# A change to a kernel

A Trainium2 kernel in Tile for eight cores. Each change is traced through the code before it is run; then its result is given, and at the end why.

## The inputs

From the reference program:

~~~python
kernel_name = 'mk_recurrent_d1_jaxref_r4_28ca3b'
~~~

The reference program's inputs, by name, type and shape, before any split over the cores:

~~~text
L0_attn_input_tensor: bfloat16 [2, 4096, 256]
L0_attn_Wx: bfloat16 [512, 256]
L0_attn_Wz: bfloat16 [512, 256]
L0_attn_conv_w: bfloat16 [512, 1, 4]
L0_attn_conv_b: bfloat16 [512]
L0_attn_Wb: bfloat16 [512, 512]
L0_attn_Wc: bfloat16 [512, 512]
L0_attn_Wdt: bfloat16 [8, 512]
L0_attn_b_dt: bfloat16 [8]
L0_attn_log_a: bfloat16 [8]
L0_attn_d_param: bfloat16 [8]
L0_attn_gn_w: bfloat16 [512]
L0_attn_gn_b: bfloat16 [512]
L0_attn_Wout: bfloat16 [256, 512]
L0_ffn_Wr: bfloat16 [256, 8]
L0_ffn_br: bfloat16 [8]
L0_ffn_W_up: bfloat16 [4, 256, 682]
L0_ffn_b_up: bfloat16 [4, 682]
L0_ffn_W_down: bfloat16 [8, 682, 256]
L0_ffn_b_down: bfloat16 [8, 256]
~~~

## The kernel

This version passes the check below.

~~~python
import ml_dtypes
import numpy as np
import concourse.bass as bass
from concourse import mybir
BF = mybir.dt.bfloat16
F32 = mybir.dt.float32
I32 = mybir.dt.int32
ALU = mybir.AluOpType
ACT = mybir.ActivationFunctionType
AX = mybir.AxisListType.X
ET = mybir.EngineType
R = 8
T = 1024
C = 8
D = 256
F = 682
NG = 4
E = 8
CAP = 64
KTOP = 1024
GROUPS = [list(range(8))]
FT = [(i * 128, min(128, F - i * 128)) for i in range(6)]
def input_shard_spec():
    return {}
def _consts():
    k = np.arange(128)
    ident = np.eye(128)
    tri = (k[:, None] <= k[None, :])
    strict = (k[:, None] > k[None, :])
    ones = np.ones((128, 128))
    blk = (k[:, None] // 64 == k[None, :] // 64)
    iota = np.broadcast_to(k[None, :], (128, 128))
    neg = np.where(k[:, None] > k[None, :], -1e30, 0.0)
    return np.concatenate([ident, tri, strict, ones, blk, iota, neg], axis=1).astype(ml_dtypes.bfloat16)
def _flags():
    out = np.zeros((8, 16), np.float32)
    for r in range(8):
        out[r, 0] = float(r % 4 != 0)
        for q in range(8):
            out[r, 1 + q] = float(q // 4 == r // 4)
        for q in range(3):
            out[r, 9 + q] = float(q < r % 4)
    return out
def kernel(tc, ins, outs):
    nc = tc.nc
    ins = {k: a[:] for k, a in ins.items()}
    out = outs[0][:]
    v, s, g, pe = nc.vector, nc.scalar, nc.gpsimd, nc.tensor
    x = ins["L0_attn_input_tensor"].rearrange("b l d -> (b l) d")
    cst_d = nc.inline_tensor(_consts(), name="kconsts")
    flg_d = nc.inline_tensor(_flags(), name="kflags")
    pid = nc.sync.partition_id()
    pidv = nc.vector.partition_id()
    with (
        tc.sbuf_pool(name="w", bufs=1) as W,
        tc.sbuf_pool(name="t2", bufs=2) as P2,
        tc.psum_pool(name="pb", bufs=2) as PB,
        tc.psum_pool(name="pm", bufs=3) as PM,
        tc.psum_pool(name="pq", bufs=1) as PQ,
        tc.manual_schedule(engines={ET.PE, ET.Activation, ET.DVE}),
    ):
        def big(dt=F32):
            return PB.tile([128, 1024], dt, name="big", tag="big")
        def md(shape, dt=F32):
            return PM.tile(shape, dt, name="md", tag="md")
        def bc(ap, shape):
            return ap.to_broadcast(shape)
        xt = W.tile([128, C, D], BF, name="xt")
        xh = W.tile([3, D], BF, name="xh")
        cst = W.tile([128, 7, 128], BF, name="cst")
        flg = W.tile([128, 16], F32, name="flg")
        s.preload_act_table_set("natural_log_exp_and_others")
        for i in range(4):
            nc.sync.dma_start(out=xt[:, 2 * i:2 * i + 2],
                              in_=x[bass.ds(pid * T + 256 * i, 256), :].rearrange("(c p) d -> p c d", p=128))
        nc.scalar.dma_start(out=cst[:], in_=cst_d[:, :].rearrange("p (a b) -> p a b", a=7))
        ident, tri, strict, ones, blk, iota, neg = (cst[:, i, :] for i in range(7))
        def loadw(name, t, p, q):
            w = W.tile([128, t, p], BF, name=name, tag=name)
            q.dma_start(out=w[:], in_=ins["L0_attn_" + name].rearrange("(t p) d -> p t d", p=128))
            return w
        wr = W.tile([128, 2, 8], BF, name="wr")
        nc.scalar.dma_start(out=wr[:], in_=ins["L0_ffn_Wr"].rearrange("(t p) e -> p t e", p=128))
        def brd(key, n):
            t = W.tile([128, n], BF, name="b_" + key)
            nc.sync.dma_start(out=t[:], in_=ins[key].unsqueeze(0).to_broadcast([128, n]))
            return t
        Wx = loadw("Wx", 4, 256, nc.scalar)
        nc.sync.dma_start(out=xh[:], in_=x[bass.ds(((pid + 7) % 8) * T + (T - 3), 3), :])
        nc.sync.dma_start(out=flg[:], in_=flg_d[bass.ds(pid, 1), :].to_broadcast([128, 16]))
        br_b = brd("L0_ffn_br", 8)
        cw = W.tile([128, 4, 4], BF, name="cw")
        nc.sync.dma_start(out=cw[:], in_=ins["L0_attn_conv_w"].rearrange("(t p) o k -> p t (o k)", p=128))
        vec = W.tile([12, 128], BF, name="vec")
        for i, key in enumerate(("conv_b", "gn_w", "gn_b")):
            nc.sync.dma_start(out=vec[4 * i:4 * i + 4, :], in_=ins["L0_attn_" + key].rearrange("(t p) -> t p", p=128))
        Wb = loadw("Wb", 4, 512, nc.sync)
        Wc = loadw("Wc", 4, 512, nc.sync)
        Wdt = W.tile([8, 512], BF, name="Wdt")
        nc.sync.dma_start(out=Wdt[:], in_=ins["L0_attn_Wdt"])
        bdt_b = brd("L0_attn_b_dt", 8)
        la_b = brd("L0_attn_log_a", 8)
        dp_b = brd("L0_attn_d_param", 8)
        Wz = loadw("Wz", 4, 256, nc.sync)
        Wo = W.tile([128, 2, 512], BF, name="Wo")
        nc.sync.dma_start(out=Wo[:], in_=ins["L0_attn_Wout"].rearrange("(t p) d -> p t d", p=128))
        bup = W.tile([4, F], BF, name="bup")
        nc.sync.dma_start(out=bup[:], in_=ins["L0_ffn_b_up"])
        Wu = W.tile([128, NG, 2, F], BF, name="Wu")
        for gi in range(NG):
            nc.sync.dma_start(out=Wu[:, gi], in_=ins["L0_ffn_W_up"][gi].rearrange("(t p) f -> p t f", p=128))
        Wd = W.tile([128, NG, 6, 2, D], BF, name="Wd", tag="Wd")
        for e in range(E):
            src = ins["L0_ffn_W_down"][e]
            nc.sync.dma_start(out=Wd[:, e // 2, 0:5, e % 2, :], in_=src[0:640].rearrange("(t p) d -> p t d", p=128))
            nc.sync.dma_start(out=Wd[0:42, e // 2, 5, e % 2, :], in_=src[640:682])
        nc.sync.dma_start(out=Wd[42:43, :, 5], in_=ins["L0_ffn_b_down"].rearrange("(g a) d -> g a d", a=2).unsqueeze(0))
        eps = W.tile([128, 1], F32, name="eps")
        v.memset(eps[:], 1e-5)
        def rsqrt(dst, var):
            s.activation(out=dst, in_=var, func=ACT.Ln, bias=eps[0:dst.shape[0], :])
            s.activation(out=dst, in_=dst, func=ACT.Exp, scale=-0.5)
        st = W.tile([128, C, 6], F32, name="st")
        mv = W.tile([128, C, 2], F32, name="mv")
        rstd = W.tile([128, C], F32, name="rstd")
        xn = W.tile([128, C, D], BF, name="xn")
        xT = W.tile([128, 2, T], BF, name="xT", tag="xT")
        xnT = W.tile([128, 2, T + 3], BF, name="xnT")
        pk = [big(BF), big(BF)]
        for c in range(C):
            for k in range(2):
                pe.transpose(pk[k][:, c * 128:(c + 1) * 128], xt[:, c, k * 128:(k + 1) * 128], ident)
            v.bn_stats(out=st[:, c], in_=xt[:, c])
            v.bn_aggr(out=mv[:, c], in_=st[:, c])
        for k in range(2):
            s.copy(out=xT[:, k], in_=pk[k][:])
        rsqrt(rstd[:], mv[:, :, 1])
        sth = W.tile([3, 6], F32, name="sth")
        mvh = W.tile([3, 2], F32, name="mvh")
        rsh = W.tile([3, 1], F32, name="rsh")
        xnh = W.tile([3, D], BF, name="xnh")
        v.bn_stats(out=sth[:], in_=xh[:])
        v.bn_aggr(out=mvh[:], in_=sth[:])
        rsqrt(rsh[:], mvh[:, 1:2])
        pr = md([128, C, 8])
        for c in range(C):
            for k in range(2):
                pe.matmul(pr[:, c], lhsT=xT[:, k, c * 128:(c + 1) * 128], rhs=wr[:, k], start=k == 0, stop=k == 1)
        pcs = md([128, 8])
        for k in range(2):
            pe.matmul(pcs[:], lhsT=ones, rhs=wr[:, k], start=k == 0, stop=k == 1)
        csum = W.tile([128, 8], F32, name="csum")
        v.tensor_copy(out=csum[:], in_=pcs[:])
        lg = W.tile([128, C, 8], F32, name="lg")
        lt = W.tile([128, C, 8], F32, name="lt")
        v.tensor_tensor(out=lt[:], in0=bc(mv[:, :, 0:1], [128, C, 8]), in1=bc(csum[:].unsqueeze(1), [128, C, 8]), op=ALU.mult)
        v.tensor_tensor(out=lg[:], in0=pr[:], in1=lt[:], op=ALU.subtract)
        v.tensor_tensor(out=lg[:], in0=lg[:], in1=bc(rstd[:].unsqueeze(2), [128, C, 8]), op=ALU.mult)
        v.tensor_tensor(out=lg[:], in0=lg[:], in1=bc(br_b[:].unsqueeze(1), [128, C, 8]), op=ALU.add)
        mx = W.tile([128, C], F32, name="mx")
        v.tensor_reduce(out=mx[:], in_=lg[:], axis=AX, op=ALU.max)
        v.tensor_tensor(out=lg[:], in0=lg[:], in1=bc(mx[:].unsqueeze(2), [128, C, 8]), op=ALU.subtract)
        s.activation(out=lg[:], in_=lg[:], func=ACT.Exp)
        sx = W.tile([128, C], F32, name="sx")
        for c in range(C):
            v.tensor_scalar(out=xn[:, c], in0=xt[:, c], scalar1=mv[:, c, 0:1], scalar2=rstd[:, c:c + 1],
                            op0=ALU.subtract, op1=ALU.mult)
        v.tensor_reduce(out=sx[:], in_=lg[:], axis=AX, op=ALU.add)
        v.reciprocal(out=sx[:], in_=sx[:])
        sc = W.tile([128, E, C], F32, name="sc")
        v.tensor_tensor(out=sc[:], in0=lg[:].rearrange("p c e -> p e c"),
                        in1=bc(sx[:].unsqueeze(1), [128, E, C]), op=ALU.mult)
        rs = W.tile([128, R, C], F32, name="rs")
        with tc.collective(replica_groups=GROUPS, shared_outs=[rs[:]], sems=1, stream="a") as cc:
            n = cc.remote_dma_broadcast_einops(rs[:], sc[:], remote_sem=cc.sems[0], rearrange="R p S f -> S p R f")
            cc.wait_inc(cc.sems[0], n, acquire=[rs[:]])
        v.tensor_scalar(out=rsh[:], in0=rsh[:], scalar1=flg[0:3, 0:1], scalar2=None, op0=ALU.mult)
        v.tensor_scalar(out=xnh[:], in0=xh[:], scalar1=mvh[:, 0:1], scalar2=rsh[:], op0=ALU.subtract, op1=ALU.mult)
        def copy(eng, dst, src):
            (s.copy if eng is s else eng.tensor_copy)(out=dst, in_=src)
        def transw(name, w, nt, kt, eng):
            o = W.tile([128, kt, nt * 128], BF, name=name + "T", tag={"Wo": "diag", "Wc": "xT"}.get(name, name + "T"))
            per = 1024 // (nt * 128)
            for k0 in range(0, kt, per):
                p = big(BF)
                for kk in range(per):
                    for t in range(nt):
                        pe.transpose(p[:, (kk * nt + t) * 128:(kk * nt + t + 1) * 128],
                                     w[:, t, (k0 + kk) * 128:(k0 + kk + 1) * 128], ident)
                copy(eng, o[:, k0:k0 + per].rearrange("p a b -> p (a b)"), p[:])
            return o
        WxT = transw("Wx", Wx, 4, 2, s)
        vecT = W.tile([128, 12], F32, name="vecT")
        p = md([128, 12], BF)
        pe.transpose(p[:], vec[:], ident[0:12, 0:12])
        s.copy(out=vecT[:], in_=p[:])
        cwf = W.tile([128, 16], F32, name="cwf")
        s.copy(out=cwf[:], in_=cw[:].rearrange("p t k -> p (t k)"))
        diag = W.tile([128, 16, 128], BF, name="diag")
        for i in range(16):
            g.tensor_scalar(out=diag[:, i], in0=ident, scalar1=cwf[:, i:i + 1], scalar2=None, op0=ALU.mult)
        for k in range(2):
            p = big(BF)
            for c in range(C):
                pe.transpose(p[:, c * 128:(c + 1) * 128], xn[:, c, k * 128:(k + 1) * 128], ident)
            v.tensor_copy(out=xnT[:, k, 3:3 + T], in_=p[:])
        p = md([128, 2, 4], BF)
        for k in range(2):
            pe.transpose(p[:, k, 0:3], xnh[:, k * 128:(k + 1) * 128], ident[0:3, 0:3])
        v.tensor_copy(out=xnT[:, :, 0:3], in_=p[:, :, 0:3])
        onesf = W.tile([128, 128], F32, name="onesf")
        v.memset(onesf[:], 1.0)
        cand = W.tile([128, 1], I32, name="cand")
        v.memset(cand[:], 1 << 29)
        junk = W.tile([128, R * C], BF, name="junk")
        rsf = rs[:].rearrange("p r c -> p (r c)")
        srch = {"b": 30, "cand": cand, "cnt": None}
        def compare():
            cnt = P2.tile([128, 1], F32, name="cnt")
            v.tensor_scalar(out=junk[:], in0=rsf, scalar1=srch["cand"][:].bitcast(F32), scalar2=0.0, op0=ALU.is_ge,
                            op1=ALU.add, accum_out=cnt[:])
            srch["cnt"] = cnt
        def tick():
            if srch["b"] < 0:
                return
            if srch["b"] == 30:
                compare()
                srch["b"] = 29
                return
            b = srch["b"]
            pc = PQ.tile([128, 1], F32, name="pc")
            pe.matmul(pc[:], lhsT=onesf[:], rhs=srch["cnt"][:], start=True, stop=True)
            m = P2.tile([128, 1], I32, name="m")
            v.tensor_scalar(out=m[:], in0=pc[:], scalar1=float(KTOP), scalar2=float(1 << b), op0=ALU.is_lt, op1=ALU.mult)
            nb = (1 << (b - 1)) if b else 0
            c2 = W.tile([128, 1], I32, name="cand%d" % b)
            v.scalar_tensor_tensor(out=c2[:], in0=m[:], scalar=nb, in1=srch["cand"][:], op0=ALU.bitwise_or, op1=ALU.bitwise_xor)
            srch["cand"] = c2
            srch["b"] = b - 1
            if b:
                compare()
        xp = W.tile([128, 4, T + 3], BF, name="xp", tag="xp")
        ph = md([128, 4, 4])
        for t in range(4):
            for k in range(2):
                pe.matmul(ph[:, t, 0:3], lhsT=WxT[:, k, t * 128:(t + 1) * 128], rhs=xnT[:, k, 0:3], start=k == 0, stop=k == 1)
        v.tensor_copy(out=xp[:, :, 0:3], in_=ph[:, :, 0:3])
        for t in range(4):
            p = big()
            for k in range(2):
                for n in range(2):
                    pe.matmul(p[:, n * 512:(n + 1) * 512], lhsT=WxT[:, k, t * 128:(t + 1) * 128],
                              rhs=xnT[:, k, 3 + n * 512:3 + (n + 1) * 512], start=k == 0, stop=k == 1)
            copy(v if t % 2 == 0 else s, xp[:, t, 3:], p[:])
        WbT = transw("Wb", Wb, 4, 4, s)
        xc = W.tile([128, 4, T], BF, name="xc")
        for t in range(4):
            p = big()
            for k in range(4):
                for n in range(2):
                    pe.matmul(p[:, n * 512:(n + 1) * 512], lhsT=diag[:, t * 4 + k],
                              rhs=xp[:, t, n * 512 + k:n * 512 + k + 512], start=k == 0, stop=k == 3)
            s.activation(out=xc[:, t], in_=p[:], func=ACT.Silu, bias=vecT[:, t:t + 1])
            tick()
        WdtT = W.tile([128, 4, 8], BF, name="WdtT")
        p = md([128, 4, 8], BF)
        for k in range(4):
            pe.transpose(p[:, k], Wdt[:, k * 128:(k + 1) * 128], ident[0:8, 0:8])
        v.tensor_copy(out=WdtT[:], in_=p[:])
        WcT = transw("Wc", Wc, 4, 4, v)
        tick()
        s.preload_act_table_set("natural_log_exp_and_others")
        pd = md([128, C, 8])
        for c in range(C):
            for k in range(4):
                pe.matmul(pd[:, c], lhsT=xc[:, k, c * 128:(c + 1) * 128], rhs=WdtT[:, k], start=k == 0, stop=k == 3)
        dr = W.tile([128, C, 8], F32, name="dr")
        v.tensor_tensor(out=dr[:], in0=pd[:], in1=bc(bdt_b[:].unsqueeze(1), [128, C, 8]), op=ALU.add)
        da = W.tile([128, C, 8], F32, name="da")
        s.activation(out=da[:], in_=dr[:], func=ACT.Abs)
        s.activation(out=da[:], in_=da[:], func=ACT.Exp, scale=-1.0)
        s.activation(out=da[:], in_=da[:], func=ACT.Ln, bias=1.0)
        ea = W.tile([128, 8], F32, name="ea")
        s.activation(out=ea[:], in_=la_b[:], func=ACT.Exp)
        BT = W.tile([128, 4, T], BF, name="BT", tag="BT")
        CT = W.tile([128, 4, T], BF, name="CT", tag="CT")
        def proj(wt, dst, t, eng):
            p = big()
            for k in range(4):
                for n in range(2):
                    pe.matmul(p[:, n * 512:(n + 1) * 512], lhsT=wt[:, k, t * 128:(t + 1) * 128],
                              rhs=xc[:, k, n * 512:(n + 1) * 512], start=k == 0, stop=k == 3)
            copy(eng, dst[:, t], p[:])
        proj(WbT, BT, 0, s)
        tick()
        dt_ = W.tile([128, C, 8], F32, name="dt_")
        v.scalar_tensor_tensor(out=dt_[:].rearrange("p c h -> p (c h)"), in0=dr[:].rearrange("p c h -> p (c h)"), scalar=0.0,
                               in1=da[:].rearrange("p c h -> p (c h)"), op0=ALU.max, op1=ALU.add)
        adt = W.tile([128, C, 8], BF, name="adt")
        v.scalar_tensor_tensor(out=adt[:], in0=dt_[:], scalar=-1.0, in1=bc(ea[:].unsqueeze(1), [128, C, 8]),
                               op0=ALU.mult, op1=ALU.mult)
        prem = md([128, 2, C * 8])
        for i, m_ in enumerate((strict, tri)):
            pe.matmul(prem[:, i], lhsT=m_, rhs=adt[:].rearrange("p c h -> p (c h)"), start=True, stop=True)
        wd = W.tile([128, C, 8], F32, name="wd")
        wdb = W.tile([128, C, 8], F32, name="wdb")
        ebias = W.tile([128, C, 8], F32, name="ebias")
        v.tensor_scalar(out=ebias[:], in0=dt_[:], scalar1=1e-37, scalar2=None, op0=ALU.max)
        s.activation(out=ebias[:], in_=ebias[:], func=ACT.Ln)
        s.activation(out=wd[:].rearrange("p c h -> p (c h)"), in_=prem[:, 0], func=ACT.Exp)
        v.tensor_tensor(out=ebias[:].rearrange("p c h -> p (c h)"), in0=ebias[:].rearrange("p c h -> p (c h)"), in1=prem[:, 1], op=ALU.subtract)
        v.tensor_tensor(out=wdb[:], in0=wd[:], in1=dt_[:], op=ALU.mult)
        proj(WbT, BT, 1, v)
        tick()
        proj(WbT, BT, 2, s)
        tick()
        proj(WbT, BT, 3, v)
        tick()
        proj(WcT, CT, 0, s)
        tick()
        ecum = W.tile([128, 4, T], BF, name="ecum", tag="ecum")
        ctot = W.tile([128, 4, C], F32, name="ctot")
        for t in range(4):
            p = big()
            for c in range(C):
                for o in (0, 64):
                    pe.matmul(p[o:o + 64, c * 128:(c + 1) * 128], lhsT=bc(adt[:, c, 2 * t + o // 64:2 * t + o // 64 + 1], [128, 64]),
                              rhs=tri, start=True, stop=True)
            s.activation(out=ecum[:, t], in_=p[:], func=ACT.Exp)
            v.tensor_copy(out=ctot[:, t], in_=p[:].rearrange("p (c i) -> p c i", c=C)[:, :, 127])
            tick()
            if t < 3:
                proj(WcT, CT, t + 1, (v, s, v)[t])
                tick()
        estart = W.tile([128, 4, C + 1], F32, name="estart")
        v.memset(estart[:, :, 0], 0.0)
        for c in range(C):
            v.tensor_tensor(out=estart[:, :, c + 1], in0=estart[:, :, c], in1=ctot[:, :, c], op=ALU.add)
        s.activation(out=estart[:], in_=estart[:], func=ACT.Exp)
        dch = W.tile([128, 4, C], F32, name="dch")
        s.activation(out=dch[:], in_=ctot[:], func=ACT.Exp)
        Cl = ecum
        for t in range(4):
            v.tensor_tensor(out=Cl[:, t], in0=CT[:, t], in1=ecum[:, t], op=ALU.mult)
        tick()
        dsel = W.tile([128, 4], F32, name="dsel")
        dpv = dp_b[:].rearrange("p (t a) -> p a t", a=2)
        v.tensor_copy(out=dsel[0:64], in_=dpv[0:64, 0])
        v.tensor_copy(out=dsel[64:128], in_=dpv[64:128, 1])
        dgd = W.tile([128, 4, 128], BF, name="dgd")
        for t in range(4):
            v.tensor_scalar(out=dgd[:, t], in0=ident, scalar1=dsel[:, t:t + 1], scalar2=None, op0=ALU.mult)
        tick()
        ysb = W.tile([128, 4, T], BF, name="ysb")
        Cg = W.tile([128, 4, T], BF, name="Cg", tag="xp")
        st_ = {"S": None, "Sb": None}
        ctxs = {}
        ems = {}
        def ssd_st(c):
            cs = slice(c * 128, (c + 1) * 128)
            p = big()
            for h in range(8):
                t, o = h // 2, (h % 2) * 64
                pe.matmul(p[:, o * 8 + t * 128:o * 8 + (t + 1) * 128], lhsT=BT[o:o + 64, t, cs], rhs=CT[o:o + 64, t, cs],
                          start=True, stop=True)
            Em = ems[c]
            v.tensor_tensor(out=Em[:].rearrange("p a b -> p (a b)"), in0=p[:], in1=Em[:].rearrange("p a b -> p (a b)"), op=ALU.mult)
        def ssd_tr(c):
            cs = slice(c * 128, (c + 1) * 128)
            p = md([128, 1024], BF)
            for t in range(4):
                pe.transpose(p[:, t * 128:(t + 1) * 128], xc[:, t, cs], ident)
                pe.transpose(p[:, 512 + t * 128:512 + (t + 1) * 128], BT[:, t, cs], ident)
            Xt = P2.tile([128, 8, 64], BF, name="Xt")
            Bt = P2.tile([128, 8, 64], BF, name="Bt")
            s.copy(out=Xt[:].rearrange("p h q -> p (h q)"), in_=p[:, 0:512])
            v.tensor_tensor(out=Bt[:], in0=p[:, 512:].rearrange("p (h q) -> p h q", h=8),
                            in1=bc(wdb[:, c].unsqueeze(2), [128, 8, 64]), op=ALU.mult)
            ctxs[c] = (Xt, Bt)
        def ssd_front(c):
            cs = slice(c * 128, (c + 1) * 128)
            p = big()
            Em = P2.tile([128, 8, 128], BF, name="Em")
            for o in range(2):
                pe.matmul(p[:, o * 512:(o + 1) * 512], lhsT=ident, rhs=bc(neg.unsqueeze(1), [128, 4, 128]), start=True, stop=False)
                for t in range(4):
                    pe.matmul(p[:, (o * 4 + t) * 128:(o * 4 + t + 1) * 128], lhsT=bc(adt[:, c, 2 * t + o:2 * t + o + 1], [128, 128]), rhs=tri,
                              start=False, stop=t == 3)
            for o in range(2):
                for t in range(4):
                    sl = o * 4 + t
                    s.activation(out=Em[:, sl], in_=p[:, sl * 128:(sl + 1) * 128], func=ACT.Exp, bias=ebias[:, c, 2 * t + o:2 * t + o + 1])
            ems[c] = Em
        def ssd_back(c):
            cs = slice(c * 128, (c + 1) * 128)
            Em, (Xt, Bt) = ems[c], ctxs[c]
            S, Sb = st_["S"], st_["Sb"]
            pt = md([128, 4, 64])
            for h in range(8):
                t, o = h // 2, (h % 2) * 64
                pe.matmul(pt[o:o + 64, t], lhsT=Bt[:, h], rhs=Xt[:, h], start=True, stop=True)
            S2 = P2.tile([128, 4, 64], F32, name="S2")
            if c == 0:
                v.tensor_copy(out=S2[:], in_=pt[:])
            else:
                v.tensor_tensor(out=S2[:], in0=S[:], in1=bc(dch[:, :, c:c + 1], [128, 4, 64]), op=ALU.mult)
                v.tensor_tensor(out=S2[:], in0=S2[:], in1=pt[:], op=ALU.add)
            st_["S"] = S2
            py = md([128, 4, 128])
            for t in range(4):
                pe.matmul(py[:, t], lhsT=dgd[:, t], rhs=xc[:, t, cs], start=t == 0, stop=False)
            if c:
                for h in range(8):
                    t, o = h // 2, (h % 2) * 64
                    pe.matmul(py[o:o + 64, t], lhsT=Sb[o:o + 64, t], rhs=Cl[o:o + 64, t, cs], start=False, stop=False)
            for h in range(8):
                t, o = h // 2, (h % 2) * 64
                pe.matmul(py[o:o + 64, t], lhsT=Xt[:, h], rhs=Em[:, (h % 2) * 4 + t], start=False, stop=h >= 6)
            s.copy(out=ysb[:, :, cs], in_=py[:])
            if c < C - 1:
                Sb = P2.tile([128, 4, 64], BF, name="Sb")
                g.tensor_copy(out=Sb[:], in_=S2[:])
                st_["Sb"] = Sb
            g.tensor_tensor(out=Cg[:, :, cs], in0=Cl[:, :, cs], in1=bc(estart[:, :, c:c + 1], [128, 4, 128]), op=ALU.mult)
        ssd_tr(0)
        ssd_front(0)
        for c in range(C):
            if c + 1 < C:
                ssd_tr(c + 1)
            ssd_st(c)
            tick()
            if c + 1 < C:
                ssd_front(c + 1)
            ssd_back(c)
            tick()
        while srch["b"] >= 0:
            tick()
        thr = W.tile([128, R, 1], F32, name="thr")
        thm = W.tile([128, 1], F32, name="thm")
        mine = W.tile([128, 260], F32, name="mine")
        v.tensor_copy(out=mine[:, 0:256].rearrange("p (t n) -> p t n", t=4), in_=st_["S"][:])
        v.tensor_copy(out=mine[:, 256:260], in_=estart[:, :, C])
        v.tensor_copy(out=thm[:], in_=srch["cand"][:].bitcast(F32))
        every = W.tile([128, R, 260], F32, name="every", tag="CT")
        with tc.collective(replica_groups=GROUPS, shared_outs=[every[:], thr[:]], sems=2, stream="a") as cc:
            n1 = cc.remote_dma_broadcast_einops(thr[:], thm[:], remote_sem=cc.sems[1], repeat="R p f -> S p R f")
            n0 = cc.remote_dma_broadcast_einops(every[:], mine[:], remote_sem=cc.sems[0], repeat="R p f -> S p R f")
            cc.wait_inc(cc.sems[1], n1, acquire=[thr[:]])
            cc.wait_inc(cc.sems[0], n0, acquire=[every[:]])
        WzT = transw("Wz", Wz, 4, 2, s)
        WoT = transw("Wo", Wo, 2, 4, v)
        bupT = W.tile([128, 6, NG], F32, name="bupT")
        p = md([128, 6, NG], BF)
        for m_, (f0, fn) in enumerate(FT):
            pe.transpose(p[0:fn, m_], bup[:, f0:f0 + fn], ident[0:4, 0:4])
        v.tensor_copy(out=bupT[:, 0:5], in_=p[:, 0:5])
        v.tensor_copy(out=bupT[0:42, 5], in_=p[0:42, 5])
        sz = W.tile([128, 4, T], BF, name="sz")
        for t in range(4):
            p = big()
            for k in range(2):
                for n_ in range(2):
                    pe.matmul(p[:, n_ * 512:(n_ + 1) * 512], lhsT=WzT[:, k, t * 128:(t + 1) * 128],
                              rhs=xnT[:, k, 3 + n_ * 512:3 + (n_ + 1) * 512], start=k == 0, stop=k == 1)
            s.activation(out=sz[:, t], in_=p[:], func=ACT.Silu)
        msk = W.tile([128, C, E], F32, name="msk")
        gmb = W.tile([128, C, E], BF, name="gmb")
        gm = W.tile([128, C, E], F32, name="gm")
        mb = W.tile([128, C, E], BF, name="mb")
        scv = sc[:].rearrange("p e c -> p c e")
        v.tensor_tensor(out=msk[:], in0=scv, in1=bc(thr[:].rearrange("p r o -> p o r"), [128, C, E]), op=ALU.is_ge)
        v.tensor_copy(out=mb[:], in_=msk[:])
        v.tensor_tensor(out=gm[:], in0=msk[:], in1=scv, op=ALU.mult)
        v.tensor_copy(out=gmb[:], in_=gm[:])
        pp = md([128, C, E])
        pt = md([128, 4, E])
        mbv = mb[:].rearrange("p (b a) e -> p a b e", a=2)
        ppv = pp[:].rearrange("p (b a) e -> p a b e", a=2)
        pe.matmul(pp[:], lhsT=tri, rhs=mb[:], start=True, stop=False)
        pe.matmul(ppv[:, 1], lhsT=ones, rhs=mbv[:, 0], start=False, stop=True)
        pe.matmul(pt[:], lhsT=ones, rhs=mbv[:, 0], start=True, stop=False)
        pe.matmul(pt[:], lhsT=ones, rhs=mbv[:, 1], start=False, stop=True)
        pos = W.tile([128, C, E], F32, name="pos")
        posb = W.tile([128, C, E], BF, name="posb")
        v.tensor_tensor(out=pos[:], in0=pp[:], in1=msk[:], op=ALU.mult)
        v.tensor_scalar(out=posb[:], in0=pos[:], scalar1=-1.0, scalar2=None, op0=ALU.add)
        PP = W.tile([128, C, E, CAP], BF, name="PP", tag="adr")
        PGs = []
        PT = W.tile([128, 4, NG, 256], BF, name="PT", tag="BT")
        xs = W.tile([128, 2, 4, E * CAP], BF, name="xs", tag="xc")
        for c in range(C):
            v.tensor_tensor(out=PP[:, c], in0=bc(iota[:, 0:CAP].unsqueeze(1), [128, E, CAP]),
                            in1=bc(posb[:, c].unsqueeze(2), [128, E, CAP]), op=ALU.is_equal)
            PG = P2.tile([128, E, CAP], BF, name="PG")
            g.tensor_tensor(out=PG[:], in0=PP[:, c], in1=bc(gmb[:, c].unsqueeze(2), [128, E, CAP]), op=ALU.mult)
            PGs.append(PG)
            b = c // 2
            if c % 2:
                p = big()
                for k in range(2):
                    for a in range(2):
                        pe.matmul(p[:, k * 512:(k + 1) * 512], lhsT=xn[:, 2 * b + a, k * 128:(k + 1) * 128],
                                  rhs=PP[:, 2 * b + a].rearrange("p e k -> p (e k)"), start=a == 0, stop=a == 1)
                s.copy(out=xs[:, :, b], in_=p[:].rearrange("p (k n) -> p k n", k=2))
                p = md([128, NG, 256], BF)
                for gi in range(NG):
                    for a in range(2):
                        pe.transpose(p[:, gi, a * 128:(a + 1) * 128], PGs[2 * b + a][:, 2 * gi:2 * gi + 2].rearrange("p e k -> p (e k)"), ident)
                v.tensor_copy(out=PT[:, b], in_=p[:])
        ovf = W.tile([128, 1], F32, name="ovf")
        ovi = W.tile([128, 1], I32, name="ovi")
        v.tensor_reduce(out=ovf[:], in_=pt[:].rearrange("p b e -> p (b e)"), axis=AX, op=ALU.max)
        v.tensor_copy(out=ovi[:], in_=ovf[:])
        base = (pidv // 4) * 4
        S0f = W.tile([128, 4, 64], F32, name="S0f")
        aq = W.tile([128, 2, 4], F32, name="aq")
        own = W.tile([128, 3, 260], F32, name="own")
        for q in range(3):
            v.tensor_scalar(out=own[:, q], in0=every[:, bass.ds(base + q, 1), :].rearrange("p o f -> p (o f)"), scalar1=flg[:, 9 + q:10 + q],
                            scalar2=None, op0=ALU.mult)
        S0v = S0f[:].rearrange("p t n -> p (t n)")
        for q in range(1, 3):
            v.tensor_scalar(out=aq[:, q - 1], in0=own[:, q, 256:260], scalar1=1.0, scalar2=flg[:, 9 + q:10 + q], op0=ALU.add, op1=ALU.subtract)
        for q in range(1, 3):
            v.tensor_tensor(out=S0f[:], in0=(own[:, 0, 0:256].rearrange("p (t n) -> p t n", t=4) if q == 1 else S0f[:]),
                            in1=bc(aq[:, q - 1].unsqueeze(2), [128, 4, 64]), op=ALU.mult)
            v.tensor_tensor(out=S0v, in0=S0v, in1=own[:, q, 0:256], op=ALU.add)
        S0 = W.tile([128, 4, 64], BF, name="S0")
        v.tensor_copy(out=S0[:], in_=S0f[:])
        yb = ysb
        gst = W.tile([128, 8], F32, name="gst")
        sq = W.tile([128, T], BF, name="sq")
        for t in range(4):
            p = big()
            for n in range(2):
                for o in (0, 64):
                    pe.matmul(p[o:o + 64, n * 512:(n + 1) * 512], lhsT=S0[o:o + 64, t],
                              rhs=Cg[o:o + 64, t, n * 512:(n + 1) * 512], start=True, stop=True)
            v.scalar_tensor_tensor(out=yb[:, t], in0=p[:], scalar=1.0, in1=ysb[:, t], op0=ALU.mult, op1=ALU.add,
                                   accum_out=gst[:, t:t + 1])
            s.activation(out=sq[:], in_=yb[:, t], func=ACT.Square, accum_out=gst[:, 4 + t:5 + t])
        gall = W.tile([128, R, 8], F32, name="gall")
        with tc.collective(replica_groups=GROUPS, shared_outs=[gall[:]], sems=1, stream="b") as cc:
            n = cc.remote_dma_broadcast_einops(gall[:], gst[:], remote_sem=cc.sems[0], repeat="R p f -> S p R f")
            cc.wait_inc(cc.sems[0], n, acquire=[gall[:]])
        v.tensor_tensor(out=gall[:], in0=gall[:], in1=bc(flg[:, 1:9].unsqueeze(2), [128, R, 8]), op=ALU.mult)
        gs = W.tile([128, 8], F32, name="gs")
        v.tensor_reduce(out=gs[:], in_=gall[:].rearrange("p r f -> p f r"), axis=AX, op=ALU.add)
        blkf = W.tile([128, 128], F32, name="blkf")
        g.tensor_copy(out=blkf[:], in_=blk)
        pg = md([128, 8])
        pe.matmul(pg[:], lhsT=blkf[:], rhs=gs[:], start=True, stop=True)
        gmean = W.tile([128, 8], F32, name="gmean")
        v.tensor_scalar(out=gmean[:], in0=pg[:], scalar1=1.0 / (4096 * 64), scalar2=None, op0=ALU.mult)
        gv = W.tile([128, 4], F32, name="gv")
        v.tensor_tensor(out=gv[:], in0=gmean[:, 0:4], in1=gmean[:, 0:4], op=ALU.mult)
        v.tensor_tensor(out=gv[:], in0=gmean[:, 4:8], in1=gv[:], op=ALU.subtract)
        v.tensor_scalar(out=gv[:], in0=gv[:], scalar1=0.0, scalar2=None, op0=ALU.max)
        rsqrt(gv[:], gv[:])
        ga = W.tile([128, 4], F32, name="ga")
        gb = W.tile([128, 4], F32, name="gb")
        v.tensor_tensor(out=ga[:], in0=gv[:], in1=vecT[:, 4:8], op=ALU.mult)
        v.tensor_tensor(out=gb[:], in0=ga[:], in1=gmean[:, 0:4], op=ALU.mult)
        v.tensor_tensor(out=gb[:], in0=vecT[:, 8:12], in1=gb[:], op=ALU.subtract)
        og = yb
        for t in range(4):
            v.tensor_scalar(out=og[:, t], in0=yb[:, t], scalar1=ga[:, t:t + 1], scalar2=gb[:, t:t + 1], op0=ALU.mult, op1=ALU.add)
            v.tensor_tensor(out=og[:, t], in0=og[:, t], in1=sz[:, t], op=ALU.mult)
        mid = W.tile([128, 2, 6, 512], BF, name="mid")
        v.memset(mid[32:43, :, 5], 1.0)
        oe = W.tile([128, 4, NG, D], BF, name="oe", tag="adr")
        for gi in range(NG):
            mg = mid[:, gi % 2]
            for m_, (f0, fn) in enumerate(FT):
                p = md([128, 512])
                for k in range(2):
                    pe.matmul(p[0:fn], lhsT=Wu[:, gi, k, f0:f0 + fn], rhs=xs[:, k, :, gi * 128:(gi + 1) * 128], start=k == 0, stop=k == 1)
                s.activation(out=mg[0:fn, m_], in_=p[0:fn], func=ACT.Silu, bias=bupT[0:fn, m_, gi:gi + 1])
            for b2 in range(2):
                p = md([128, 2, D])
                for b1 in range(2):
                    b = 2 * b2 + b1
                    for m_ in range(6):
                        kn = (128, 128, 128, 128, 128, 43)[m_]
                        for j in range(2):
                            pe.matmul(p[64 * j:64 * j + 64, b1], lhsT=mg[0:kn, m_, b * 128 + j * 64:b * 128 + j * 64 + 64],
                                      rhs=Wd[0:kn, gi, m_, j], start=m_ == 0, stop=m_ == 5)
                v.tensor_copy(out=oe[:, 2 * b2:2 * b2 + 2, gi], in_=p[:])
        gf = W.tile([128, C, D], BF, name="gf", tag="Wb")
        for b in range(4):
            p = md([128, 2, D])
            for a in range(2):
                for gi in range(NG):
                    pe.matmul(p[:, a], lhsT=PT[:, b, gi, a * 128:(a + 1) * 128], rhs=oe[:, b, gi], start=gi == 0, stop=gi == NG - 1)
            s.activation(out=gf[:, 2 * b:2 * b + 2], in_=p[:], func=ACT.Silu)
        acc = W.tile([128, C, D], F32, name="acc", tag="ecum")
        cntr = nc.values_load(ovi[0:1, 0:1], engines=(ET.PE, ET.Activation, ET.DVE), min_val=0, max_val=256)
        with tc.If(cntr > CAP):
            for gi in range(NG):
                for hf in range(2):
                    mg = mid[:, hf]
                    for m_, (f0, fn) in enumerate(FT):
                        p = md([128, 512])
                        for k in range(2):
                            pe.matmul(p[0:fn], lhsT=Wu[:, gi, k, f0:f0 + fn],
                                      rhs=xnT[:, k, 3 + hf * 512:3 + (hf + 1) * 512], start=k == 0, stop=k == 1)
                        s.activation(out=mg[0:fn, m_], in_=p[0:fn], func=ACT.Silu, bias=bupT[0:fn, m_, gi:gi + 1])
                    for c1 in range(4):
                        c = hf * 4 + c1
                        p = md([128, 2, D])
                        for m_ in range(6):
                            kn = (128, 128, 128, 128, 128, 43)[m_]
                            pe.matmul(p[:], lhsT=mg[0:kn, m_, c1 * 128:(c1 + 1) * 128], rhs=Wd[0:kn, gi, m_], start=m_ == 0, stop=m_ == 5)
                        for j in range(2):
                            e = 2 * gi + j
                            if e == 0:
                                v.tensor_scalar(out=acc[:, c], in0=p[:, j], scalar1=gm[:, c, e:e + 1], scalar2=None, op0=ALU.mult)
                            else:
                                v.scalar_tensor_tensor(out=acc[:, c], in0=p[:, j], scalar=gm[:, c, e:e + 1], in1=acc[:, c],
                                                       op0=ALU.mult, op1=ALU.add)
            s.activation(out=gf[:], in_=acc[:], func=ACT.Silu)
        res = W.tile([128, C, D], BF, name="res", tag="Wc")
        for c in range(C):
            p = md([128, D])
            for k in range(4):
                pe.matmul(p[:], lhsT=og[:, k, c * 128:(c + 1) * 128], rhs=WoT[:, k], start=k == 0, stop=k == 3)
            tmp = P2.tile([128, D], F32, name="tmp")
            v.tensor_tensor(out=tmp[:], in0=p[:], in1=gf[:, c], op=ALU.mult)
            v.tensor_tensor(out=res[:, c], in0=tmp[:], in1=xt[:, c], op=ALU.add)
        full = W.tile([128, R, C * D], BF, name="full", tag="Wd")
        with tc.collective(replica_groups=GROUPS, shared_outs=[full[:]], sems=1, stream="b") as cc:
            n = cc.remote_dma_broadcast_einops(full[:], res[:].rearrange("p c d -> p (c d)"), remote_sem=cc.sems[0],
                                               repeat="R p f -> S p R f")
            cc.wait_inc(cc.sems[0], n, acquire=[full[:]])
        ov = out.rearrange("b l d -> (b l) d").rearrange("(r c p) d -> r p c d", r=R, p=128)
        for r in range(R):
            nc.sync.dma_start(out=ov[r], in_=full[:, r].rearrange("p (c d) -> p c d", c=C))
~~~

## The check

Each version is built for the chip and then run in the instruction-level simulator with its race detector on. The run must end, and the outputs must be finite and agree with the reference within bounds. A version can fail by a data race, a semaphore race, a deadlock, NaN or inf, wrong values, a read of memory that it has not written, or a refusal by the build. The simulator fills memory that was never written with NaN and refuses most reads of bytes that still belong to an earlier tile. Tile gives a tile its slot at its first write; tiles of one tag take their slots in the order in which the code first writes them, while other ready work may be reordered; a deadlock over slots is found when the kernel is built. The race detector takes semaphore waits and drains, with what follows from them, as order. Queue order serves between TensorE's matmuls and transposes, except in the row-tile case below; on another engine it does not order a compute instruction's write after an earlier compute instruction's read, whatever the distance. It also counts as data races, when nothing orders them, two engines on one PSUM bank and 32-partition quadrant, reads included; two matmuls from different row tiles of one tiling mode into one bank and quadrant; and two Pool instructions in which different Q7 cores both read or both write the same 16 partitions, the cores being counted from each operand's start partition. A wait on an engine's compute instruction covers its earlier compute instructions. Most reads of SBUF or PSUM bytes last written under another tensor's name are refused, padding included.

## Change 1, to the kernel above

~~~diff
--- before.py
+++ after.py
@@ -2,6 +2,7 @@
 import numpy as np
 import concourse.bass as bass
 from concourse import mybir
+from concourse.libnrt import PhysicalAddress, get_dma_mask_from_physical, logical_to_physical_core_id
 BF = mybir.dt.bfloat16
 F32 = mybir.dt.float32
 I32 = mybir.dt.int32
@@ -627,11 +628,28 @@
             tmp = P2.tile([128, D], F32, name="tmp")
             v.tensor_tensor(out=tmp[:], in0=p[:], in1=gf[:, c], op=ALU.mult)
             v.tensor_tensor(out=res[:, c], in0=tmp[:], in1=xt[:, c], op=ALU.add)
-        full = W.tile([128, R, C * D], BF, name="full", tag="Wd")
-        with tc.collective(replica_groups=GROUPS, shared_outs=[full[:]], sems=1, stream="b") as cc:
-            n = cc.remote_dma_broadcast_einops(full[:], res[:].rearrange("p c d -> p (c d)"), remote_sem=cc.sems[0],
-                                               repeat="R p f -> S p R f")
-            cc.wait_inc(cc.sems[0], n, acquire=[full[:]])
-        ov = out.rearrange("b l d -> (b l) d").rearrange("(r c p) d -> r p c d", r=R, p=128)
-        for r in range(R):
-            nc.sync.dma_start(out=ov[r], in_=full[:, r].rearrange("p (c d) -> p c d", c=C))
+        full = nc.dram_tensor("full_rows", [R, T, D], BF)
+        ov = out.rearrange("b l d -> (b l) d").rearrange("(r t) d -> r t d", r=R)
+        with tc.collective(replica_groups=GROUPS, shared_outs=[full[:]], sems=4, stream="b") as cc:
+            for arm in tc.SwitchCoreId([ET.Pool], n=512):
+                rank = arm.logical % 8
+                phys0 = logical_to_physical_core_id(arm.logical - rank, arm.node_id_4 & 1, trn_type="TRN2")
+                pa0 = PhysicalAddress.from_phys(phys0)
+                if not rank:
+                    cc.wait_entry_barrier(synchronizes=[full[:]])
+                for b in range(4):
+                    if rank:
+                        for c in (2 * b, 2 * b + 1):
+                            cc.remote_dma_fused([bass.RemoteDMATransfer(
+                                dma_engine_mask=get_dma_mask_from_physical(arm.pa.phys, phys0), srcs=[res[:, c]],
+                                dsts=[bass.Dst(full[rank, c * 128:(c + 1) * 128], rid=pa0.rid, pnc=pa0.pnc, write_sem=cc.sems[b].sem)])])
+                    else:
+                        total = sum(2 * bin(get_dma_mask_from_physical(
+                            logical_to_physical_core_id(arm.logical + r, arm.node_id_4 & 1, trn_type="TRN2"), phys0)).count("1")
+                            for r in range(1, R))
+                        cc.wait_inc(cc.sems[b], total, acquire=[full[1:R, b * 256:(b + 1) * 256]])
+        with tc.If(pid == 0):
+            for b in range(4):
+                rows = slice(b * 256, (b + 1) * 256)
+                nc.sync.dma_start(out=ov[0, rows].rearrange("(a p) d -> p a d", p=128), in_=res[:, 2 * b:2 * b + 2])
+                nc.sync.dma_start(out=ov[1:R, rows], in_=full[1:R, rows])
~~~

### Trace

1. The hunks, in order.
 - The import adds `PhysicalAddress`, `get_dma_mask_from_physical` and `logical_to_physical_core_id`. No buffer is touched.
 - The SBUF tile `full` of tag `Wd` (8 × 2048 bf16, 32 KiB per partition) goes. A DRAM tensor `full_rows` of shape [8, 1024, 256] bf16 replaces it.
 - The broadcast on stream "b" with one semaphore goes. A collective with four semaphores replaces it, written per core on Pool: ranks 1 to 7 send `res`, and rank 0 waits.
 - `wait_entry_barrier` stands in the rank 0 arm only.
 - The store loop, which ran on all cores from SBUF, becomes eight DMAs on SP inside `tc.If(pid == 0)`.

2. Imports. The helpers run while the kernel is traced. Their bodies are not printed, so nothing is decided here.

3. Space and names. `Wd` loses its second tile, so SBUF demand does not grow. The weights keep their slot until their last matmul. `full_rows` is a new DRAM name. Its plane 0 is never written; does anything read it? The only reads are `full[1:R, rows]`, so planes 1 to 7 alone are read. This closes.

4. Layout. `res[:, c]` is [128, 256], partition p holding row c*128+p, because `xt` was loaded with `"(c p) d -> p c d"`.
 - For rank 3, b=0: c=0 goes to `full[3, 0:128]` and c=1 to `full[3, 128:256]`.
 - For b=2: c=4 and 5 reach rows 512 to 767. For b=3: c=6 and 7 reach rows 768 to 1023.
 - `ov` is `"(r t) d -> r t d"`, so `ov[3, 512:768]` is global rows 3584 to 3839, rank 3's rows 512 to 767. The removed `"(r c p) d"` mapping names the same rows.
 - For rank 0, `res[:, 2 * b:2 * b + 2]` meets `ov[0, rows]` viewed as `"(a p) d -> p a d"`; for b=3, a=0 is rows 768 to 895, chunk 6. The shapes [128, 2, 256] agree.
 
 The SBUF operand has its partitions in dim 0, which the Trainium skill requires of a DMA; the blocking is on the DRAM side. This closes.

5. Memories and dtypes. All transfers are bf16 to bf16, so no cast arises on SP. Each remote DMA reads SBUF and writes the peer's HBM. Is that destination a legal kind? The Trainium skill, in its page on debugging hangs, speaks of a remote DMA into HBM as counting like the semaphore write that ends it, so the form exists. How `bass.Dst` finds the peer's HBM address is left out. The operand itself carries `rid=pa0.rid, pnc=pa0.pnc` and a view of a tensor named in `shared_outs`.

6. Semaphore counts. For each b a sender issues two DMAs, c = 2b and 2b+1, both with `write_sem=cc.sems[b].sem`.
 - The receiver's total is `2 * popcount(mask)` over r = 1 to 7. In rank 0's arm `arm.logical + r` is the sender's logical id, and the mask call is the sender's with arguments in the same order.
 - If a mask had 16 bits, a sender would give 32 and the seven 224; with 2 bits, 28. Either way the wait demands every increment, provided that each engine in the mask posts one.
 - Does an early increment of block 1 fill block 0's count? No: `cc.sems[0]` to `cc.sems[3]` are four semaphores, one per block.
 - Within one block the two DMAs share one semaphore, but the wait asks for the sum of both, so a partial mixture cannot satisfy it.

7. The send after its producer. `res[:, c]` is written by `v.tensor_tensor(out=res[:, c], ...)` on DVE. The Pool DMA names `srcs=[res[:, c]]`, so Tile can order it after DVE. Nothing writes `res` afterwards. This closes.

8. The barrier. `if not rank: cc.wait_entry_barrier(...)`: the call stands in rank 0's arm alone. Does a remote write meet an earlier access of `full_rows` on rank 0? Nothing accesses it earlier, and rank 0's only later accesses are reads after `cc.wait_inc`. So the data need no barrier from the senders.

9. The barrier again, for semaphores. Could a sender's increment reach a semaphore that rank 0 still waits on for `gall`, also on stream "b"?
 - A sender has passed its own `gall` wait, which proves that rank 0 sent `gst`, not that rank 0 finished waiting.
 - If `cc.sems[0]` were the same physical semaphore in both collectives and nothing held the senders back, an early increment could count toward `gall`, which would be a semaphore race.
 - Whether a later collective of a stream is given the earlier one's semaphores is in lines left out, and so is what the entry barrier orders. The verdict cannot rest on it, and the suspicion stays open.

10. The receive side. Rank 0's Pool runs four waits, each with `acquire=[full[1:R, b * 256:(b + 1) * 256]]`. SP's `in_=full[1:R, rows]` names the same bytes, so Tile orders the read after the acquire. `res` for `ov[0, rows]` is local. The eight stores write disjoint rows of `out`. This closes.

11. Deadlock. Senders wait for no data from rank 0 in this block. Rank 0 waits for an entry signal and then for the sends, which follow from each sender's own `res`. Nothing that a sender needs comes after rank 0's wait, so no cycle is visible. The overflow branch uses PE, Activation and DVE and ends before `res`.

12. The branch on SP. `pid` comes from `nc.sync.partition_id()`, and the body holds only `nc.sync.dma_start`. So the condition's engine is the one that needs it. On ranks 1 to 7 the body is skipped.

13. Output on other cores. In the kernel before the change every core stored all 8 planes; now `out` is stored on rank 0 alone. If the comparison reads every core's `out`, seven of them hold the NaN fill. The printed text says "the outputs" and does not name the core, and `input_shard_spec` returns `{}`. With rank 0's output the result is complete: 8 × 1024 rows. This too stays open.

14. Neighbours on Pool. The last Pool work before the sends is `g.tensor_copy(out=blkf[:], in_=blk)`, which shares no bytes with `res`. DMAs queue behind it without conflict. Transposes in this kernel go through PE, so no crossbar transpose stands beside the remote writes.

15. Weighing. Row mapping, totals, acquires and producers all agree. Two matters remain: what the entry barrier orders, which would matter if semaphores are reused (a semaphore race), and output stored on one core only, which would matter if all are compared (NaN). Neither follows from a printed line. The riskiest new access is the remote write into `full[rank, c * 128:(c + 1) * 128]`; it has no earlier reader, and the later read is closed by `cc.wait_inc(cc.sems[b], total, ...)`. The forecast is a pass, with moderate confidence.

Verdict before the run: it passes the check (chance of passing: 56 in 100).

### Result

The version passed the check.

## Why change 1 passed

A near version produced NaN or inf:

~~~text
concourse.bass_interp.WorkerFailure: Worker process crashed during simulation: 2 (exit code 1), 4 (exit code 1), 6 (exit code 1)
Worker 2 raised bass_rust.NonfiniteError: full_rows has 65536 nan elements, 100%
(The other workers' errors are in this exception's `raised`, and on stderr.)
~~~

From that version to this one:

~~~diff
--- before.py
+++ after.py
@@ -629,6 +629,6 @@
             v.tensor_tensor(out=tmp[:], in0=p[:], in1=gf[:, c], op=ALU.mult)
             v.tensor_tensor(out=res[:, c], in0=tmp[:], in1=xt[:, c], op=ALU.add)
-        full = nc.dram_tensor("full_rows", [R, 4, 128, 2 * D], BF)
-        ov = out.rearrange("b l d -> (b l) d").rearrange("(r b a p) d -> r b p a d", r=R, b=4, p=128)
+        full = nc.dram_tensor("full_rows", [R, T, D], BF)
+        ov = out.rearrange("b l d -> (b l) d").rearrange("(r t) d -> r t d", r=R)
         with tc.collective(replica_groups=GROUPS, shared_outs=[full[:]], sems=4, stream="b") as cc:
             for arm in tc.SwitchCoreId([ET.Pool], n=512):
@@ -640,15 +640,16 @@
                 for b in range(4):
                     if rank:
-                        cc.remote_dma_fused([bass.RemoteDMATransfer(
-                            dma_engine_mask=get_dma_mask_from_physical(arm.pa.phys, phys0),
-                            srcs=[res[:, 2 * b:2 * b + 2].rearrange("p c d -> p (c d)")],
-                            dsts=[bass.Dst(full[rank, b], rid=pa0.rid, pnc=pa0.pnc, write_sem=cc.sems[b].sem)])])
+                        for c in (2 * b, 2 * b + 1):
+                            cc.remote_dma_fused([bass.RemoteDMATransfer(
+                                dma_engine_mask=get_dma_mask_from_physical(arm.pa.phys, phys0), srcs=[res[:, c]],
+                                dsts=[bass.Dst(full[rank, c * 128:(c + 1) * 128], rid=pa0.rid, pnc=pa0.pnc, write_sem=cc.sems[b].sem)])])
                     else:
-                        total = sum(bin(get_dma_mask_from_physical(
+                        total = sum(2 * bin(get_dma_mask_from_physical(
                             logical_to_physical_core_id(arm.logical + r, arm.node_id_4 & 1, trn_type="TRN2"), phys0)).count("1")
                             for r in range(1, R))
-                        cc.wait_inc(cc.sems[b], total, acquire=[full[:, b]])
-        for b in range(4):
-            nc.sync.dma_start(out=ov[0, b], in_=res[:, 2 * b:2 * b + 2])
-            for r in range(1, R):
-                (nc.scalar if r % 2 else nc.sync).dma_start(out=ov[r, b], in_=full[r, b].rearrange("p (a d) -> p a d", a=2))
+                        cc.wait_inc(cc.sems[b], total, acquire=[full[1:R, b * 256:(b + 1) * 256]])
+        with tc.If(pid == 0):
+            for b in range(4):
+                rows = slice(b * 256, (b + 1) * 256)
+                nc.sync.dma_start(out=ov[0, rows].rearrange("(a p) d -> p a d", p=128), in_=res[:, 2 * b:2 * b + 2])
+                nc.sync.dma_start(out=ov[1:R, rows], in_=full[1:R, rows])
~~~

The change could most easily have broken at the stores that read `full`. Only rank 0 ever receives: the senders all address `full[rank, ...]` with `rid=pa0.rid, pnc=pa0.pnc`, and `cc.wait_inc(cc.sems[b], total, ...)` stands in rank 0's arm alone. On the other seven cores `full_rows` is never written.

`with tc.If(pid == 0):` keeps the reads of `full` on the core that holds data, and `full[1:R, rows]` leaves out plane 0, which nobody sends.

The near version lacked the first guard. Its loop `for r in range(1, R)` left out plane 0 too, but stored `full[r, b]` on every core. Worker 2 stopped on `full_rows has 65536 nan elements, 100%`; one `full[r, b]` is 128 × 512 = 65536 elements, so a whole read block was unwritten.

On rank 0 the read follows the data. `wait_inc` by itself executes nothing; it makes the later reads of the `acquire=` bytes wait for the count, and a reader after the join takes the largest count over the arms. The `acquire` range and the SP read are the same rows, and `2 *` in `total` matches the two DMAs per block. That only the core that receives may read `full` comes from the code and the message together.

The trace in hindsight. Steps 3, 6 and 10 carry the pass on rank 0. The line that separates the two versions was passed over in step 12, which notes that ranks 1 to 7 skip the body but not that they would otherwise read unwritten bytes, and the riskiest access in step 15 was placed on the remote write.

False: step 10, "Rank 0's Pool runs four waits", and step 11's "Rank 0 waits for an entry signal and then for the sends" as far as the sends go. `wait_inc` holds no engine by default, so Pool runs none of the four; SP's four reads of `full` wait.

Steps 9 and 13 rested on left-out lines. The pass settles both for the check: no semaphore race was reported, and outputs stored on rank 0 alone sufficed. On a chip, not run.

To carry over. When a gather to all cores becomes a gather to one, check that every read of the receive buffer is confined to the receiving core and to the planes that some peer writes.
